# A change to a kernel

A Trainium2 kernel in Tile. Each change is traced through the code before it is run; then its result is given, and at the end why.

## The inputs

From the reference program:

~~~python
kernel_name = 'mk_xattn_seq_d4_seqx_r8_71b4a1'
~~~

The reference program's inputs, by name, type and shape:

~~~text
x: float32 [8, 256, 128]
ctx_512: float32 [8, 64, 64]
mask_BxSxS_ik0: int32 [8, 256, 256]
mask_Bx1xS2_if1: int32 [8, 1, 64]
L0_xattn_Wq: float32 [128, 128]
L0_xattn_Wk: float32 [128, 64]
L0_xattn_Wv: float32 [128, 64]
L0_xattn_Wo: float32 [128, 128]
L0_xattn_gate_w1: float32 [64, 192]
L0_xattn_gate_b1: float32 [64]
L0_xattn_gate_w2: float32 [1, 64]
L0_xattn_gate_b2: float32 [1]
L0_xattn_ent_w: float32 [1, 128]
L0_xattn_ent_b: float32 [1]
L0_xattn_ln_scale: float32 [128]
L0_xattn_ln_bias: float32 [128]
L0_xattn_mem_pos_embed: float32 [1, 64, 128]
L1_xattn_Wq: float32 [128, 128]
L1_xattn_bq: float32 [128]
L1_xattn_Wk: float32 [64, 128]
L1_xattn_bk: float32 [128]
L1_xattn_Wv: float32 [64, 128]
L1_xattn_bv: float32 [128]
L1_xattn_Wo: float32 [128, 128]
L1_xattn_bo: float32 [128]
L2_xattn_norm_g: float32 [128]
L2_xattn_norm_b: float32 [128]
L2_xattn_sa_kv: float32 [6, 128, 2048]
L2_xattn_sa_q: float32 [6, 128, 1024]
L2_xattn_sa_ow: float32 [6, 1024, 128]
L2_xattn_sa_ob: float32 [6, 128]
L2_xattn_ca_kv: float32 [6, 64, 2048]
L2_xattn_ca_q: float32 [6, 128, 1024]
L2_xattn_ca_ow: float32 [6, 1024, 128]
L2_xattn_ca_ob: float32 [6, 128]
L2_xattn_ff_w1: float32 [6, 128, 512]
L2_xattn_ff_b1: float32 [6, 512]
L2_xattn_ff_w2: float32 [6, 512, 128]
L2_xattn_ff_b2: float32 [6, 128]
L2_xattn_pre_g: float32 [6, 128]
L2_xattn_pre_b: float32 [6, 128]
L3_xattn_Wq: float32 [128, 128]
L3_xattn_bq: float32 [128]
L3_xattn_Wk: float32 [64, 128]
L3_xattn_bk: float32 [128]
L3_xattn_Wv: float32 [64, 128]
L3_xattn_bv: float32 [128]
L3_xattn_gamma: float32 [128]
L3_xattn_beta: float32 [128]
~~~

## The kernel

This version passes the check below. Parts that the changes do not touch are left out, as marked.

~~~python
from contextlib import ExitStack
import concourse.bass as bass
import concourse.tile as tile
from concourse import mybir
from concourse.masks import make_identity
from concourse._compat import with_exitstack
F32 = mybir.dt.float32
I32 = mybir.dt.int32
BF16 = mybir.dt.bfloat16
AF = mybir.ActivationFunctionType
ALU = mybir.AluOpType
AX = mybir.AxisListType
PSUM = bass.MemoryType.PSUM
P = 128
B, S, D = 8, 256, 128
M, DM = 64, 64
NL, H, HD, FF = 6, 16, 64, 512
HC = H * HD // P
NT = B * S // P
QT = S // P
BIG = 1.0e30
@with_exitstack
def tile_xattn_stack(ctx: ExitStack, tc: tile.TileContext, io, out: bass.AP):
    nc = tc.nc
    const = ctx.enter_context(tc.tile_pool(name="const", bufs=1))
    wpool = ctx.enter_context(tc.tile_pool(name="wpool", bufs=1))
    act = ctx.enter_context(tc.tile_pool(name="act", bufs=2))
    small = ctx.enter_context(tc.tile_pool(name="small", bufs=4))
    heap = ctx.enter_context(tc.tile_pool(name="heap", bufs=1))
    psum = ctx.enter_context(tc.tile_pool(name="psum", bufs=4, space=PSUM))
    counter = [0]
    def uniq(base):
        counter[0] += 1
        return f"{base}_{counter[0]}"
    def two_banks(base):
        return psum.tile([P, 1024], F32, tag="ps", name=uniq(base))
    def one_bank(base):
        return two_banks(base)[:, :512]
    def tp_tile():
        return one_bank("tp")
    def mm_tile():
        return one_bank("mm")
    def big(tag, bufs=4, shape=(P, 1024), dtype=F32):
        return heap.tile(list(shape), dtype, tag=tag, name=uniq(tag), bufs=bufs)
    def sb(shape, tag, bufs=2, pool=None):
        return (pool or act).tile(shape, F32, tag=tag, name=uniq(tag), bufs=bufs)
    def sm(shape, tag):
        return small.tile(shape, F32, tag=tag, name=uniq(tag))
    def load_const(name, shape):
        t_ = const.tile(shape, F32, tag=name, name=name)
        nc.sync.dma_start(out=t_, in_=io[name])
        return t_
    def bcast_rows(name, parts=P):
        v = io[name]
        t_ = const.tile([parts, v.shape[0]], F32, tag=name, name=name)
        nc.sync.dma_start(out=t_, in_=v.partition_broadcast(parts))
        return t_
    def column(name):
        v = io[name]
        t_ = const.tile([v.shape[0], 1], F32, tag=name, name=name)
        nc.sync.dma_start(out=t_, in_=v.unsqueeze(1))
        return t_
    room = {
        "first": [sb([P, 4096], "eTc", 2, heap), 0],
# ... lines 65 to 68 left out
    def place(where, n, rows=P):
        whole, used = room[where]
        room[where][1] = used + n
        assert used + n <= whole.shape[-1]
        return whole[:rows, used : used + n]
    def load_into(where, name, rows, n, queue=None):
        t_ = place(where, n, rows)
        (queue or nc.sync).dma_start(out=t_, in_=io[name])
        return t_
    def bcast_into(where, name):
        t_ = place(where, D)
        nc.sync.dma_start(out=t_, in_=io[name].partition_broadcast(P))
        return t_
    ident = const.tile([P, P], F32, tag="ident", name="ident")
    make_identity(nc, ident)
    t = const.tile([P, NT, D], F32, tag="t", name="t")
    x_v = io["x"].rearrange("b (j p) d -> p (b j) d", p=P)
    ctx2 = const.tile([P, B, M], F32, tag="ctx2", name="ctx2")
# ... lines 87 to 105 left out
    mask_in = []
    for i, tag in enumerate("kkqq"):
        mask_in.append(big(tag, shape=(P, 2, QT, S), dtype=I32))
        nc.sync.dma_start(out=mask_in[i], in_=mask_v[:, 2 * i : 2 * i + 2])
    ln0_g = column("L0_ln_scale")
# ... lines 111 to 120 left out
    norm_b = column("L2_norm_b")
    pre_g = load_const("L2_pre_gT", [D, NL])
    pre_b = load_const("L2_pre_bT", [D, NL])
    ff_b1 = load_const("L2_ff_b1T", [P, NL, FF // P])
    w3q = load_const("L3_Wq", [D, D])
    w3k = load_const("L3_Wk", [DM, D])
# ... lines 127 to 132 left out
    mhalf = const.tile([P, QT], F32, tag="mhalf", name="mhalf")
    nc.gpsimd.memset(mhalf, -0.5)
    ones = const.tile([B, P], F32, tag="ones", name="ones")
    nc.gpsimd.memset(ones, 1.0)
    tiny = const.tile([B, 1], F32, tag="tiny", name="tiny")
    nc.gpsimd.memset(tiny, 1e-9)
    hmask = const.tile([P, H], F32, tag="hmask", name="hmask")
    nc.gpsimd.memset(hmask, 1.0)
    nc.gpsimd.affine_select(
        out=hmask, in_=hmask, compare_op=ALU.is_ge, fill=0.0, base=0,
        pattern=[[-8, H]], channel_multiplier=1,
    )
    nc.gpsimd.affine_select(
        out=hmask, in_=hmask, compare_op=ALU.is_ge, fill=0.0, base=7,
        pattern=[[8, H]], channel_multiplier=-1,
    )
    hmask8 = const.tile([P, 8], F32, tag="hmask8", name="hmask8")
    for r in range(2):
        rows = slice(64 * r, 64 * r + 64)
        nc.vector.tensor_copy(hmask8[rows], hmask[rows, 8 * r : 8 * r + 8])
    cmask = const.tile([P, 4], F32, tag="cmask", name="cmask")
    nc.gpsimd.memset(cmask, 1.0)
    nc.gpsimd.affine_select(
        out=cmask, in_=cmask, compare_op=ALU.is_ge, fill=0.0, base=0,
        pattern=[[-32, 4]], channel_multiplier=1,
    )
    nc.gpsimd.affine_select(
        out=cmask, in_=cmask, compare_op=ALU.is_ge, fill=0.0, base=31,
        pattern=[[32, 4]], channel_multiplier=-1,
    )
    W = {}
    def load_sa(l):
        sk = sb([D, H * HD], "w_sk", 1, wpool)
        nc.sync.dma_start(out=sk, in_=io["L2_sa_kv"][l][:, : H * HD])
        sv = sb([D, 4, 2, 2 * HD], "w_sv", 1, wpool)
        sv_v = io["L2_sa_kv"][l][:, H * HD :].rearrange("p (g a x) -> p a g x", g=2, a=4)
        for a in range(4):
            nc.sync.dma_start(out=sv[:, a], in_=sv_v[:, a])
        sq = sb([D, H * HD], "w_sq", 1, wpool)
        nc.sync.dma_start(out=sq, in_=io["L2_sa_q"][l])
        sow = sb([P, HC, D], "w_sow", 1, wpool)
        nc.sync.dma_start(out=sow, in_=io["L2_sa_ow"][l].rearrange("(c p) d -> p c d", p=P))
        ob = sb([P, D], "w_sob", 1, wpool)
        nc.sync.dma_start(out=ob, in_=io["L2_sa_ob"][l].partition_broadcast(P))
        W["sa", l] = (sk, sv, sq, sow, ob)
    def load_ca(l):
        ckv = sb([P, H * HD], "w_ckv", 1, wpool)
        for i in range(2):
            nc.sync.dma_start(
                out=ckv[DM * i : DM * i + DM],
                in_=io["L2_ca_kv"][l][:, H * HD * i : H * HD * (i + 1)],
            )
        cq = sb([D, H * HD], "w_cq", 1, wpool)
        nc.sync.dma_start(out=cq, in_=io["L2_ca_q"][l])
        cow = sb([P, HC, D], "w_cow", 1, wpool)
        nc.sync.dma_start(out=cow, in_=io["L2_ca_ow"][l].rearrange("(c p) d -> p c d", p=P))
        ob = sb([P, D], "w_cob", 1, wpool)
        nc.sync.dma_start(out=ob, in_=io["L2_ca_ob"][l].partition_broadcast(P))
        W["ca", l] = (ckv, cq, cow, ob)
    def load_ff(l):
        w1 = sb([D, FF], "w_f1", 1, wpool)
        nc.sync.dma_start(out=w1, in_=io["L2_ff_w1"][l])
        w2 = sb([P, FF // P, D], "w_f2", 1, wpool)
        nc.sync.dma_start(out=w2, in_=io["L2_ff_w2"][l].rearrange("(c p) d -> p c d", p=P))
        ob = sb([P, D], "w_fb", 1, wpool)
        nc.sync.dma_start(out=ob, in_=io["L2_ff_b2"][l].partition_broadcast(P))
        W["ff", l] = (w1, w2, ob)
    dram = ctx.enter_context(tc.tile_pool(name="dram", bufs=1, space=bass.MemoryType.DRAM))
    mask_d = dram.tile([B, S, S], BF16, tag="mask_d", name="mask_d")
    mask_dv = mask_d.rearrange("b (x q) k -> b q x k", q=32)
    def load_mask(b):
        nm = act.tile([P, S // 32, S], BF16, tag="nm", name=uniq("nm"), bufs=2)
        for a in range(4):
            nc.sync.dma_start(out=nm[32 * a : 32 * a + 32], in_=mask_dv[b])
        return nm
    nm2 = const.tile([P, B, M], BF16, tag="nm2", name="nm2")
    nc.vector.memset(nm2, 0.0)
    ones0 = const.tile([P, 32], BF16, tag="ones0", name="ones0")
    nc.vector.memset(ones0, 0.0)
    nc.vector.memset(ones0[0:1], 1.0)
    def stats(xin, eps):
        st = sm([P, QT, 6], "st")
        mv = sm([P, QT, 2], "mv")
        for j in range(QT):
            nc.vector.bn_stats(st[:, j, :], xin[:, j, :])
            nc.vector.bn_aggr(mv[:, j, :], st[:, j, :])
        ve = sm([P, QT], "ve")
        nc.gpsimd.tensor_scalar(ve, mv[:, :, 1], eps, None, ALU.add)
        rstd = sm([P, QT], "rstd")
        nc.gpsimd.tensor_tensor(rstd, ve, mhalf, ALU.pow)
        return mv, rstd
    def tt(b):
        return t[:, QT * b : QT * (b + 1), :]
    plan = {}
    def at(tick, phase, fn):
        plan.setdefault(tick, []).append((phase, fn))
    def copy_to(out_, in_, on_vector=False):
        if on_vector:
            nc.vector.tensor_copy(out_, in_)
        else:
            nc.scalar.copy(out_, in_)
    def residual(b, bias):
        tb = sb([P, QT, D], "tb", 3)
        nc.gpsimd.tensor_tensor(
            tb, tt(b), bias.unsqueeze(1).to_broadcast([P, QT, D]), ALU.add
        )
        return tb
    def values_of(b, wvo):
        ps = two_banks("mm").rearrange("p (r k x) -> p r k x", r=2, k=2)
# ... lines 242 to 251 left out
        vw = big("v", shape=(P, 2, 2, 2, D))
        nc.scalar.copy(
            vw.rearrange("p r k g d -> p (r k g d)"), ps.rearrange("p r k x -> p (r k x)")
        )
        return vw
    def plan_weights_64(tick, qt, qT, keys, values, mask, take):
        tl = {}
        def scores():
            sc = two_banks("sc").rearrange("p (q x) -> p q x", q=4)
            if mask is None:
                for i in range(4):
                    for a in range(4):
# ... lines 264 to 273 left out
                        )
                tl["sc"] = sc.rearrange("p q x -> p (q x)")
                return
            for q in range(4):
# ... lines 278 to 285 left out
                for a in range(4):
# ... lines 287 to 289 left out
                    )
            tl["sc"] = sc.rearrange("p q x -> p (q x)")
        def lower():
            sc = tl.pop("sc")
            e = big("e", shape=(P, 16, M))
            nc.scalar.copy(e.rearrange("p h k -> p (h k)"), sc)
            m = sm([P, 16], "m16")
            nc.vector.tensor_reduce(m, sc.rearrange("p (h k) -> p h k", k=M), AX.X, ALU.max)
            nc.gpsimd.tensor_tensor(
                e, e, m.unsqueeze(2).to_broadcast([P, 16, M]), ALU.subtract
            )
            tl["e"] = e
        def exps():
            nc.scalar.activation(tl["e"], tl["e"], AF.Exp)
        def divide():
            r = sm([P, 16], "r16")
            nc.vector.tensor_reduce(r, tl["e"], AX.X, ALU.add)
            nc.vector.reciprocal(r, r)
            nc.gpsimd.tensor_tensor(
                tl["e"], tl["e"], r.unsqueeze(2).to_broadcast([P, 16, M]), ALU.mult
            )
        def turn():
            e = tl.pop("e").rearrange("p (q h) (k x) -> p (h k) q x", q=4, x=32)
            eT = big("k" if mask is None else "o", shape=(P, 8, 4, 32))
            for i in range(2):
                nc.vector.transpose(eT[:, 4 * i : 4 * i + 4], e[:, 4 * i : 4 * i + 4])
            tl["eT"] = eT
        def sums_by_head():
            ps = mm_tile()
            eT, vw = tl.pop("eT"), values()
            for k in range(2):
                for j in range(4):
                    nc.tensor.matmul(
                        ps[32 * j : 32 * j + 32, :P], lhsT=vw[:, 4 * k + j, :],
                        rhs=eT[:, 2 * j + k].rearrange("p q x -> p (q x)"),
                        start=(k == 0), stop=(k == 1),
                    )
            tl["oT"] = sb([P, P], "o0", 3)
            nc.scalar.copy(tl["oT"], ps[:, :P])
        def outputs():
            ps = mm_tile()
            nc.tensor.matmul(
                ps[:, :D], lhsT=tl.pop("oT"), rhs=S0["wo"], start=True, stop=True
            )
            take(ps)
        def sums():
            ps = mm_tile()
            eT, vw = tl.pop("eT"), values()
            for s in range(8):
                g, r, k = s // 4, s // 2 % 2, s % 2
                nc.tensor.matmul(
                    ps[:, :D], lhsT=eT[:, s].rearrange("p q x -> p (q x)"),
                    rhs=vw[:, r, k, g, :], start=(s == 0), stop=(s == 7),
                )
            take(ps)
        at(tick, 1, scores)
        at(tick, 2, lower)
        at(tick + 1, 2.4, divide)
        at(tick + 2, 2.5, turn)
        if mask is None:
            at(tick + 1, 2.05, exps)
            at(tick + 3, 3.0, sums_by_head)
            at(tick + 3, 4.6, outputs)
        else:
            at(tick, 8, exps)
            at(tick + 3, 3.0, sums)
    S0 = {}
    def keys(w, out_, bias=None):
        ps = mm_tile()
        nc.tensor.matmul(
            ps, lhsT=w, rhs=ctx_all.rearrange("p b m -> p (b m)"), start=True, stop=True
        )
        if bias is None:
            nc.vector.tensor_tensor(
                out_, ps.rearrange("p (b m) -> p b m", b=B),
                posT.unsqueeze(1).to_broadcast([D, B, M]), ALU.add,
            )
        else:
            nc.vector.tensor_scalar(
                out_, ps.rearrange("p (b m) -> p b m", b=B), bias, None, ALU.add
            )
    def small_keys(where, w, bias=None):
        out_ = place(where, B * M).rearrange("p (b m) -> p b m", b=B)
        keys(w, out_, bias)
        return out_
    xT = place("first", B * S)
    gate = const.tile([P, NT], F32, tag="gate", name="gate")
    flag = const.tile([P, B], F32, tag="flag", name="flag")
    nflag = const.tile([P, B], F32, tag="nflag", name="nflag")
    cg = const.tile([64, B], F32, tag="cg", name="cg")
    def turn_x(c):
        ps = tp_tile()
        for j in range(4):
            nc.tensor.transpose(ps[:, j * P : (j + 1) * P], t[:, 4 * c + j, :], ident)
        copy_to(xT[:, c * 512 : (c + 1) * 512], ps, c % 2 == 0)
    def keys_l0():
        S0["k0T"] = small_keys("second", w0k)
    def logits():
        esel = place("second", B * B).rearrange("p (a b) -> p a b", a=B)
        nc.vector.memset(esel, 0.0)
        for b in range(B):
            nc.vector.tensor_copy(esel[:, b, b : b + 1], entw)
        lg_ps = mm_tile()
        for b in range(B):
            nc.tensor.matmul(
                lg_ps[:B, :S], lhsT=esel[:, b, :], rhs=xT[:, b * S : (b + 1) * S],
                start=(b == 0), stop=(b == B - 1),
            )
        S0["lg"] = [big("e")]
        lg, aw, law = (S0["lg"][0][:B, i * S : (i + 1) * S] for i in range(3))
        nc.vector.tensor_scalar(lg, lg_ps[:B, :S], entb, None, ALU.add)
        lmax = sm([B, 1], "lmax")
        nc.vector.tensor_reduce(lmax, lg, AX.X, ALU.max, negate=True)
        lsum = sm([B, 1], "lsum")
        nc.scalar.activation(aw, lg, AF.Exp, bias=lmax, accum_out=lsum)
        nc.vector.reciprocal(lsum, lsum)
        nc.vector.tensor_scalar(aw, aw, lsum, None, ALU.mult)
        S0["lg"] += [aw, law]
    def entropy():
        _, aw, law = S0.pop("lg")
        nc.scalar.activation(law, aw, AF.Ln, bias=tiny)
        nc.vector.tensor_mul(law, law, aw)
        nent = sm([B, 1], "lmax")
        nc.vector.tensor_reduce(nent, law, AX.X, ALU.add)
        read = sm([B, 1], "read")
        nc.vector.tensor_scalar(read, nent, -1.0, None, ALU.is_lt)
        S0["rdiag"] = sm([B, B], "rdiag")
        nc.vector.tensor_scalar(S0["rdiag"], ident[:B, :B], read, None, ALU.mult)
    def pool_context():
        S0["pooled"] = sm([DM, B], "pooled")
        nc.vector.tensor_reduce(S0["pooled"], ctx_all, AX.X, ALU.add)
        nc.vector.tensor_scalar(S0["pooled"], S0["pooled"], 1.0 / M, None, ALU.mult)
    def gate_context():
        cg_ps = mm_tile()
        nc.tensor.matmul(cg_ps[:64, :B], lhsT=w1b, rhs=S0["pooled"], start=True, stop=True)
        nc.vector.tensor_scalar(cg, cg_ps[:64, :B], b1g, None, ALU.add)
    def gate_inputs():
        S0["h"] = []
        for half in range(2):
            ps = two_banks("mm")
            for i in range(2):
                c = 2 * half + i
                nc.tensor.matmul(
                    ps[:64, i * 512 : (i + 1) * 512], lhsT=w1a,
                    rhs=xT[:, c * 512 : (c + 1) * 512], start=True, stop=True,
                )
            S0["h"].append(ps)
    def gate_hidden():
        S0["hs"] = [big("k"), big("k")]
        for b in range(B):
            h = S0["hs"][b // 4][:64, (b % 4) * S : (b % 4 + 1) * S]
            ps = S0["h"][b // 4][:64, (b % 4) * S : (b % 4 + 1) * S]
            nc.scalar.activation(h, ps, AF.Sigmoid, bias=cg[:, b : b + 1])
            nc.vector.scalar_tensor_tensor(h, ps, cg[:, b : b + 1], h, ALU.add, ALU.mult)
    def gates():
        ps = mm_tile()
        for n in range(NT):
            nc.tensor.matmul(
                ps[:, n : n + 1], lhsT=S0["hs"][n // 8][:64, (n % 8) * P : (n % 8 + 1) * P],
                rhs=w2g, start=True, stop=True,
            )
        nc.scalar.activation(gate, ps[:, :NT], AF.Sigmoid, bias=b2g)
    def flags():
        ps = mm_tile()
        nc.tensor.matmul(ps[:, :B], lhsT=ones, rhs=S0["rdiag"], start=True, stop=True)
        nc.vector.tensor_copy(flag, ps[:, :B])
        nc.vector.tensor_scalar(nflag, flag, -1.0, 1.0, ALU.mult, ALU.add)
    def turn_outputs():
        perm = place("first", P)
        nc.gpsimd.tensor_copy(
            perm.rearrange("p (j a f) -> p j a f", j=4, a=4),
            ident.rearrange("p (a j f) -> p j a f", j=4, a=4),
        )
        ps = mm_tile()
        nc.tensor.matmul(ps[:, :D], lhsT=perm, rhs=w0o, start=True, stop=True)
        S0["wo"] = place("first", D)
        nc.vector.tensor_copy(S0["wo"], ps[:, :D])
    def fold_l1():
        scale = float(D) ** -0.5
        k1T = S0["k1T"] = small_keys("third", w1k, b1k)
        tps = tp_tile()
        nc.tensor.transpose(tps[:, :P], w1q, ident)
        wqT = place("second", P)
        nc.scalar.mul(wqT, tps[:, :P], scale)
        S0["wqT"] = wqT
    def fold_l1_keys():
        scale = float(D) ** -0.5
        k1T, wqT = S0["k1T"], S0["wqT"]
        ps = mm_tile()
        nc.tensor.matmul(
            ps, lhsT=wqT, rhs=k1T.rearrange("p b m -> p (b m)"), start=True, stop=True
        )
        S0["K1q"] = place("third", B * M).rearrange("p (b m) -> p b m", b=B)
        nc.scalar.copy(S0["K1q"].rearrange("p b m -> p (b m)"), ps)
        S0["bqb"] = place("fourth", P)
        nc.vector.tensor_scalar(S0["bqb"], b1q.to_broadcast([P, P]), scale, None, ALU.mult)
    def fold_l1_values():
        tps = tp_tile()
        nc.tensor.transpose(tps[:, :DM], w1v, ident[:DM, :DM])
        wvT = place("second", DM)
        nc.scalar.copy(wvT, tps[:, :DM])
        bvb = place("second", P)
        nc.vector.tensor_copy(bvb, b1v.to_broadcast([P, P]))
        S0["wvT"], S0["bvb"] = wvT, bvb
    def fold_l1_outputs():
        wvT, bvb = S0["wvT"], S0["bvb"]
        ps = two_banks("mm")
        nc.tensor.matmul(ps[:DM, :D], lhsT=wvT, rhs=w1o, start=True, stop=True)
        nc.tensor.matmul(ps[:, 512 : 512 + D], lhsT=bvb, rhs=w1o, start=True, stop=True)
        wvo = place("second", D)
        bvo = place("second", D)
        nc.scalar.copy(wvo[:DM], ps[:DM, :D])
        nc.scalar.copy(bvo, ps[:, 512 : 512 + D])
        S0["wvo1"], S0["bvo"] = wvo, bvo
    def values_l1():
        ps = two_banks("mm")
        for j in range(QT):
            for b in range(B):
# ... lines 508 to 510 left out
                )
        S0["VW1"] = sb([P, B, D], "AT", 1, heap)
        nc.vector.tensor_tensor(
            S0["VW1"], ps.rearrange("p (b d) -> p b d", b=B),
            S0["bvo"].unsqueeze(1).to_broadcast([P, B, D]), ALU.add,
        )
    def mask_keys():
        mi = big("q", dtype=I32)
        mi = mi[0:1, : B * M].rearrange("p (b m) -> p b m", b=B)
        nc.sync.dma_start(out=mi, in_=io["mask_Bx1xS2_if1"].rearrange("b o m -> o b m"))
        nc.vector.tensor_scalar(nm2[0:1], mi, 0.0, -BIG, ALU.is_equal, ALU.mult)
    mask_bf = []
    def mask(i):
        if i % 2 == 0:
            mask_bf.append(big("v", shape=(P, 4, QT, S), dtype=BF16))
        nc.vector.tensor_scalar(
            mask_bf[i // 2][:, 2 * (i % 2) : 2 * (i % 2) + 2], mask_in[i], 0.0, -BIG,
            ALU.is_equal, ALU.mult,
        )
    def store_masks():
        for i in range(2):
            nc.sync.dma_start(
                out=mask_d[4 * i : 4 * i + 4].rearrange("b (h p) k -> p b h k", p=P),
                in_=mask_bf[i],
            )
    def plan_start():
        at(-4, 0, lambda: turn_x(0))
        at(-4, 1, keys_l0)
        at(-4, 2, pool_context)
        for c in range(1, 4):
            at(0, 3.1 + 0.1 * c, lambda c=c: turn_x(c))
        at(0, 3.6, gate_context)
        at(1, 3.0, gate_inputs)
        at(1, 3.1, gate_hidden)
        at(1, 3.2, turn_outputs)
        for i in range(4):
            at(1, 8.5, lambda i=i: mask(i))
        at(1, 8.6, store_masks)
        at(2, 3.4, gates)
        at(2, 3.6, logits)
        at(3, 4, entropy)
        at(3, 4.1, fold_l1)
        at(4, 4, flags)
        at(4, 4.1, fold_l1_keys)
        at(5, 4, fold_l1_values)
        at(6, 4, fold_l1_outputs)
        at(7, 4, values_l1)
        at(16, 6, mask_keys)
    def plan_l0(b, T):
        st = {}
        def queries():
            ps = mm_tile()
            nc.tensor.matmul(
                ps[:, :S], lhsT=w0q, rhs=xT[:, b * S : (b + 1) * S], start=True, stop=True
            )
            st["q"] = sb([P, QT, D], "xn", 3).rearrange("p a d -> p (a d)")
            nc.scalar.mul(st["q"], ps[:, :S], 8.0 ** -0.5)
        def spread_keys():
            st["k"] = big("q", shape=(D, 8, M))
            nc.gpsimd.tensor_tensor(
                st["k"], S0["k0T"][:, b].unsqueeze(1).to_broadcast([D, 8, M]),
                hmask8.unsqueeze(2).to_broadcast([D, 8, M]), ALU.mult,
            )
        def make_values():
            ps = mm_tile()[:, : 2 * 32].rearrange("p (k x) -> p k x", k=2)
            for k in range(2):
                for a in range(4):
# ... lines 578 to 581 left out
                    )
            st["VW"] = big("v")[:, :256].rearrange("p (s x) -> p s x", x=32)
            nc.vector.tensor_tensor(
                st["VW"].rearrange("p s (a f) -> p s a f", a=4),
                ps.rearrange("p k (j f) -> p (k j) f", j=4).unsqueeze(2).to_broadcast(
                    [P, 8, 4, 8]
                ),
                cmask.unsqueeze(1).unsqueeze(3).to_broadcast([P, 8, 4, 8]), ALU.mult,
            )
        def add(qt, ps):
            if qt == 0:
                st["y"] = sb([P, QT, D], "y")
            n = QT * b + qt
            nc.vector.scalar_tensor_tensor(
                st["y"][:, qt, :], ps[:, :D], gate[:, n : n + 1], t[:, n, :], ALU.mult, ALU.add
            )
        def moments():
            mv, rstd = stats(st["y"], 1e-5)
            nm = sm([P, QT], "nm")
            nc.gpsimd.tensor_tensor(nm, mv[:, :, 0], rstd, ALU.mult)
            st["nm"], st["rstd"] = sm([P, QT], "nm0"), rstd
            nc.gpsimd.tensor_scalar(st["nm"], nm, -1.0, None, ALU.mult)
        def normal():
            y = st["y"]
            for j in range(QT):
                nc.scalar.activation(
                    y[:, j, :], y[:, j, :], AF.Identity, scale=st["rstd"][:, j : j + 1],
                    bias=st["nm"][:, j : j + 1],
                )
            st["kept"] = sb([P, QT, D], "tb", 3)
            nc.scalar.mul(st["kept"], tt(b), nflag[:, b : b + 1])
        def scaled():
            ps = tp_tile()
            y = st.pop("y")
            for j in range(QT):
                nc.tensor.transpose(ps[:, j * P : (j + 1) * P], y[:, j, :], ident)
            st["yT"] = sb([D, S], "tT", 5)
            nc.scalar.activation(st["yT"], ps[:, :S], AF.Identity, scale=ln0_g, bias=ln0_b)
        def mix():
            ps = tp_tile()
            yT = st.pop("yT")
            for j in range(QT):
                nc.tensor.transpose(
                    ps[:, j * P : (j + 1) * P], yT[:, j * P : (j + 1) * P], ident
                )
            nc.vector.scalar_tensor_tensor(
                tt(b), ps[:, :S].rearrange("p (a d) -> p a d", a=QT), flag[:, b : b + 1],
                st.pop("kept"), ALU.mult, ALU.add,
            )
        at(T - 2, 3.3, queries)
        at(T - 2, 7, spread_keys)
        at(T + 2, 3.2, make_values)
        for qt in range(QT):
            plan_weights_64(
                T + qt, qt, lambda: st["q"], lambda: st["k"], lambda: st["VW"], None,
                lambda ps, qt=qt: add(qt, ps),
            )
        at(T + 4, 6, moments)
        at(T + 5, 2.95, normal)
        at(T + 5, 4.8, scaled)
        at(T + 6, 4.7, mix)
    def plan_l1(b, T):
        st = {}
        def trans():
            ps = tp_tile()
            for j in range(QT):
                nc.tensor.transpose(ps[:, j * P : (j + 1) * P], tt(b)[:, j, :], ident)
            st["tT"] = sb([D, S], "tT", 5)
            nc.scalar.copy(st["tT"], ps[:, :S])
            st["tb"] = residual(b, b1o)
        def weights():
            sc = mm_tile()
            for j in range(QT):
                nc.tensor.matmul(
                    sc[:, j * M : (j + 1) * M], lhsT=st["tT"][:, j * P : (j + 1) * P],
                    rhs=S0["K1q"][:, b, :], start=True, stop=False,
                )
                nc.tensor.matmul(
                    sc[:, j * M : (j + 1) * M], lhsT=S0["bqb"], rhs=S0["k1T"][:, b, :],
                    start=False, stop=True,
                )
            nm = sm([P, QT], "nm1")
            nc.vector.tensor_reduce(
                nm, sc[:, :P].rearrange("p (j k) -> p j k", j=QT), AX.X, ALU.max, negate=True
            )
            st["e"] = sb([P, P], "e1")
            st["r"] = sm([P, QT], "r1")
            for j in range(QT):
                nc.scalar.activation(
                    st["e"][:, j * M : (j + 1) * M], sc[:, j * M : (j + 1) * M], AF.Exp,
                    bias=nm[:, j : j + 1], accum_out=st["r"][:, j : j + 1],
                )
        def turn():
            nc.vector.reciprocal(st["r"], st["r"])
            tps = tp_tile()
            nc.tensor.transpose(tps[:, :P], st.pop("e"), ident)
            st["eT"] = sb([P, P], "o0", 3)
            nc.scalar.copy(st["eT"], tps[:, :P])
        def values():
            ps = two_banks("mm").rearrange("p (j x) -> p j x", j=QT)
            eT = st.pop("eT")
            for j in range(QT):
                rows = slice(j * M, (j + 1) * M)
                nc.tensor.matmul(
                    ps[:, j, :D], lhsT=eT[rows, :], rhs=S0["VW1"][rows, b, :],
                    start=True, stop=True,
                )
            for j in range(QT):
                nc.vector.scalar_tensor_tensor(
                    t[:, QT * b + j, :], ps[:, j, :D], st["r"][:, j : j + 1], st["tb"][:, j, :],
                    ALU.mult, ALU.add,
                )
        for n, step in enumerate((trans, weights, turn, values)):
            at(T + n, 4.5 - 0.1 * n, step)
    def ahead(b, stats_at, normal_at, tT_at, g, bias, st, on_scalar=True):
        def moments():
            st["mv"] = sm([P, QT, 2], "mv")
            for j in range(QT):
                six = sm([P, 6], "six")
                nc.vector.bn_stats(six, tt(b)[:, j, :])
                nc.vector.bn_aggr(st["mv"][:, j, :], six)
        def scales():
            mv = st["mv"]
            ve = sm([P, QT], "ve")
            nc.gpsimd.tensor_scalar(ve, mv[:, :, 1], 1e-5, None, ALU.add)
            st["rstd"] = sm([P, QT], "rstd")
            nc.gpsimd.tensor_tensor(st["rstd"], ve, mhalf, ALU.pow)
            if on_scalar:
                nm = sm([P, QT], "nm")
                nc.gpsimd.tensor_tensor(nm, mv[:, :, 0], st["rstd"], ALU.mult)
                st["nm"] = sm([P, QT], "nm2")
                nc.gpsimd.tensor_scalar(st["nm"], nm, -1.0, None, ALU.mult)
        def normal():
            st["xn"] = sb([P, QT, D], "xn", 3)
            for j in range(QT):
                if on_scalar:
                    nc.scalar.activation(
                        st["xn"][:, j, :], tt(b)[:, j, :], AF.Identity,
                        scale=st["rstd"][:, j : j + 1], bias=st["nm"][:, j : j + 1],
                    )
                else:
                    nc.vector.tensor_scalar(
                        st["xn"][:, j, :], tt(b)[:, j, :], st["mv"][:, j, 0:1],
                        st["rstd"][:, j : j + 1], ALU.subtract, ALU.mult,
                    )
        def trans():
            ps = tp_tile()
            xn = st.pop("xn")
            for j in range(QT):
                nc.tensor.transpose(ps[:, j * P : (j + 1) * P], xn[:, j, :], ident)
            st["tT"] = sb([D, S], "tT", 5)
            nc.scalar.activation(st["tT"], ps[:, :S], AF.Identity, scale=g, bias=bias)
        at(*stats_at, moments)
        at(stats_at[0], 8.4, scales)
        at(*normal_at, normal)
        at(*tT_at, trans)
    def plan_sa(l, b, T):
        st = {"q": [], "k": [], "v": [], "oT": [], "eT": []}
        def project(w, tag, scale, c4, on_vector):
            res = big(tag, shape=(P, HC // 2, S))
            ps = two_banks("mm")
# ... lines 743 to 754 left out
        def project_v(half_):
# ... lines 756 to 767 left out
            st["v"].append(res)
        def plan_weights(tick, second, g, jj):
            tl = {}
            def scores():
# ... lines 772 to 783 left out
            def exps():
# ... lines 785 to 798 left out
                tl["e"], tl["rs"] = e, rs
            def divide():
                e, rs = tl["e"], tl["rs"]
                nc.vector.reciprocal(rs, rs)
                for i in range(4):
                    nc.gpsimd.tensor_scalar(
                        e[:, i, :], e[:, i, :], rs[:, i : i + 1], 1.0, ALU.mult, ALU.mult
                    )
            def turn():
                e = tl.pop("e")
                if len(st["eT"]) <= g:
                    st["eT"].append(sb([P, 2, 8, 8, 32], "eTc", 2, heap))
                eT = st["eT"][g]
                for r in range(2):
                    nc.vector.transpose(
                        eT[:, r, :, 2 * jj : 2 * jj + 2, :],
                        e[:, 2 * r : 2 * r + 2, :].rearrange("p j (k x) -> p k j x", x=32),
                    )
# ... lines 817 to 819 left out
            at(tick + second, 2.2 if second else 8.1, turn)
        def values(g):
            ops = [two_banks("mm").rearrange("p (a x) -> p a x", a=2) for _ in range(2)]
            for kb in range(8):
                for a in range(4):
                    for r in range(2):
                        rows = slice(32 * a, 32 * a + 32)
                        nc.tensor.matmul(
                            ops[a // 2][r * HD : (r + 1) * HD, a % 2, :S],
                            lhsT=st["v"][kb // 4][
                                rows, kb % 4, (2 * g + r) * HD : (2 * g + r + 1) * HD
                            ],
                            rhs=st["eT"][g][rows, r, kb].rearrange("p a x -> p (a x)"),
                            start=(kb == 0), stop=(kb == 7),
                        )
            oT = big("o", shape=(P, HC // 2, S))
            st["oT"].append(oT)
            for i in range(2):
                copy_to(oT[:, 2 * i : 2 * i + 2, :], ops[i][:, :, :S], i == 0)
        def out_proj():
            sow = W["sa", l][3]
            st["ps"] = mm_tile()
            for j in range(QT):
                for c in range(HC):
                    nc.tensor.matmul(
                        st["ps"][:, j * D : (j + 1) * D],
                        lhsT=st["oT"][c // 4][:, c % 4, j * P : (j + 1) * P],
                        rhs=sow[:, c, :], start=(c == 0), stop=(c == HC - 1),
                    )
        def add_out():
            nc.vector.tensor_add(
                tt(b), st.pop("ps")[:, :S].rearrange("p (a d) -> p a d", a=QT), st["tb"]
            )
        def res():
            st["tb"] = residual(b, W["sa", l][4])
        def mask():
            st["nm"] = load_mask(b)
# ... lines 857 to 872 left out
    def plan_ca_weights(l, T):
        st = {}
        W["fold", l] = st
        def turned(i):
            w = W["ca", l][i]
            z = big("o", shape=(P, 4, HC, 32))
            nc.vector.transpose(z, w.rearrange("p (c j x) -> p j c x", j=4, x=32))
            zd = dram.tile([4, 32, 4, HC * 32], F32, tag="wd", name=uniq("wd"), bufs=2)
            for j in range(4):
                nc.sync.dma_start(
                    out=zd[j].rearrange("b i x -> i b x"),
                    in_=z[:, j].rearrange("p c x -> p (c x)"),
                )
            W["cab", l, i] = zd
        def fetched(i):
            w = W["ca", l][i]
            nc.sync.dma_start(out=w, in_=W.pop(("cab", l, i)).rearrange("j b i x -> (j b) (i x)"))
            st[i] = w.rearrange("p (i c x) -> p i c x", i=4, x=32)
        def regrouped():
            st["kvT"] = big("o", shape=(P, HC, 4, 32))
            nc.gpsimd.tensor_copy(st["kvT"].rearrange("p c i x -> p i c x"), st[0])
        def folded(name, part, w, scale=None):
            def fn():
                tiles = [two_banks("mm").rearrange("p (c d) -> p c d", c=HC) for _ in range(2)]
                res = sb([P, HC, D], name, 1, heap)
                for c in range(HC):
                    for r in range(2):
# ... lines 900 to 907 left out
                for r in range(2):
                    rows = slice(r * HD, (r + 1) * HD)
                    if scale is None:
                        nc.scalar.copy(res[rows], tiles[r][rows])
                    else:
                        nc.scalar.mul(res[rows], tiles[r][rows], scale)
                st[name] = res
# ... lines 915 to 918 left out
        at(T + 1, 8.05, regrouped)
        at(T + 2, 3.6, folded("AT", 0, lambda c: st[1][:, :, c, :], HD ** -0.5))
        at(T + 3, 3.6, folded("WVO", 1, lambda c: W["ca", l][2][:, c, :]))
    keys_of = {}
    def plan_ca(l, b, T):
        st = {}
        fold = W["fold", l]
        def keys_both():
            res = [big("q", shape=(D, 4, 4, M)) for _ in range(2)]
            for g in range(2):
                ps = two_banks("mm").rearrange("p (r a x) -> p r a x", r=2, a=4)
                for a in range(4):
                    for r in range(2):
                        rows = slice(r * DM, (r + 1) * DM)
                        nc.tensor.matmul(
                            ps[:, r, a, :], lhsT=fold["AT"][rows, 4 * g + a, :],
                            rhs=ctx2[rows, b : b + 2, :].rearrange("p b m -> p (b m)"),
                            start=True, stop=True,
                        )
                for i in range(2):
                    nc.scalar.copy(
                        res[i][:, :, 2 * g : 2 * g + 2, :].rearrange("p a r k -> p r a k"),
                        ps[:, :, :, i * M : (i + 1) * M],
                    )
            keys_of[b], keys_of[b + 1] = res
        def make_values():
            st["VW"] = values_of(b, fold["WVO"])
        def res():
            st["tb"] = residual(b, W["ca", l][3])
        ahead(b, (T - 4, 6), (T - 3, 2.95), (T - 2, 2.9), norm_g, norm_b, st)
        if b % 2 == 0:
            at(T - 2, 3.7, keys_both)
        at(T + 2, 3.2, make_values)
        at(T + 2, 7, res)
        def add(qt, ps):
            nc.vector.tensor_add(t[:, QT * b + qt, :], ps[:, :D], st["tb"][:, qt, :])
        for qt in range(QT):
            plan_weights_64(
                T + qt, qt, lambda: st["tT"], lambda: keys_of[b], lambda: st["VW"],
                nm2[:, b].unsqueeze(1).to_broadcast([P, 4, M]), lambda ps, qt=qt: add(qt, ps),
            )
    def plan_ff(l, b, T, T_second):
        st = {}
        def first():
            w1 = W["ff", l][0]
            hT = big("o", shape=(P, FF // P, S))
            ps = two_banks("mm")
            for c in range(FF // P):
                nc.tensor.matmul(
                    ps[:, c * S : (c + 1) * S], lhsT=w1[:, c * P : (c + 1) * P], rhs=st["tT"],
                    start=True, stop=True,
                )
            for c in range(FF // P):
                nc.scalar.activation(
                    hT[:, c, :], ps[:, c * S : (c + 1) * S], AF.Relu, bias=ff_b1[:, l, c : c + 1]
                )
            st["hT"] = hT
            st["tb"] = residual(b, W["ff", l][2])
        def second():
            w2 = W["ff", l][1]
            ps = mm_tile()
            hT = st.pop("hT")
            for j in range(QT):
                for c in range(FF // P):
                    nc.tensor.matmul(
                        ps[:, j * D : (j + 1) * D], lhsT=hT[:, c, j * P : (j + 1) * P],
                        rhs=w2[:, c, :], start=(c == 0), stop=(c == FF // P - 1),
                    )
            nc.vector.tensor_add(
                tt(b), ps[:, :S].rearrange("p (a d) -> p a d", a=QT), st["tb"]
            )
        ahead(b, (T - 3, 6), (T - 2, 3.3), (T - 1, 2.9), pre_g[:, l : l + 1], pre_b[:, l : l + 1], st)
        at(T, 3.1, first)
        at(T_second, 3.2, second)
    out_v = out.rearrange("b (j p) d -> b p j d", p=P)
    def plan_l3(b, T):
        st = {}
        def trans():
            ps = tp_tile()
            for j in range(QT):
                nc.tensor.transpose(ps[:, j * P : (j + 1) * P], tt(b)[:, j, :], ident)
            st["tT"] = sb([D, S], "tT", 5)
            nc.scalar.copy(st["tT"], ps[:, :S])
        def project():
            ps = mm_tile()
            nc.tensor.matmul(ps[:, :S], lhsT=w3q, rhs=st.pop("tT"), start=True, stop=True)
            nc.tensor.matmul(
                ps[:M, S : S + D], lhsT=ctx2[:DM, b], rhs=w3v, start=True, stop=True
            )
            st["q"] = sb([D, S], "q1")
            nc.vector.tensor_scalar(
                st["q"], ps[:, :S], b3q, float(D) ** -0.5, ALU.add, ALU.mult
            )
            st["v"] = sb([M, D], "v1")
            nc.vector.tensor_add(st["v"], ps[:M, S : S + D], b3v)
        def weights():
            sc = mm_tile()
            nc.tensor.matmul(sc[:M, :S], lhsT=S0["k3T"][:, b], rhs=st.pop("q"), start=True, stop=True)
            nm = sm([M, 1], "nm3")
            nc.vector.tensor_reduce(nm, sc[:M, :S], AX.X, ALU.max, negate=True)
            st["e"] = sb([M, S], "tT", 5)
            st["rs"] = sm([M, 1], "rs3")
            nc.scalar.activation(st["e"], sc[:M, :S], AF.Exp, bias=nm, accum_out=st["rs"])
        def values():
            v, rs = st.pop("v"), st.pop("rs")
            nc.vector.reciprocal(rs, rs)
            nc.vector.tensor_scalar(v, v, rs, None, ALU.mult)
            ps = mm_tile()
            for j in range(QT):
                nc.tensor.matmul(
                    ps[:, j * D : (j + 1) * D], lhsT=st["e"][:, j * P : (j + 1) * P], rhs=v,
                    start=True, stop=True,
                )
            y = st["y"] = sb([P, QT, D], "y")
            nc.vector.tensor_add(y, ps[:, :S].rearrange("p (a d) -> p a d", a=QT), tt(b))
            st["norm"] = stats(y, 1e-6)
        def finish():
            y, (mv, rstd) = st.pop("y"), st.pop("norm")
            for j in range(QT):
                nc.vector.tensor_scalar(
                    y[:, j, :], y[:, j, :], mv[:, j, 0:1], rstd[:, j : j + 1],
                    ALU.subtract, ALU.mult,
                )
            nc.gpsimd.tensor_tensor(y, y, ln3_g.unsqueeze(1).to_broadcast([P, QT, D]), ALU.mult)
            nc.gpsimd.tensor_tensor(y, y, ln3_b.unsqueeze(1).to_broadcast([P, QT, D]), ALU.add)
            nc.sync.dma_start(out=out_v[b], in_=y)
        for n, step in enumerate((trans, project, weights, values, finish)):
            at(T + n, 4.5 - 0.1 * n, step)
    at(0, -1, lambda: load_sa(0))
    at(8, -1, lambda: load_ca(0))
    at(8, -0.9, lambda: load_ff(0))
    plan_start()
    for b in range(B):
        plan_l0(b, 2 * b)
        plan_l1(b, 2 * b + 7)
    T0 = 2 * B + 1
    for l in range(NL):
        T_ca = T0 + 4 * B
        T_next = T_ca + 2 * B
        for b in range(B):
            plan_sa(l, b, T0 + 4 * b)
        plan_ca_weights(l, T_ca - 6)
        for b in range(B):
            plan_ca(l, b, T_ca + 2 * b)
            T_ff = T_ca + 2 * b + 7
            plan_ff(l, b, T_ff, T_ff + (2 if l + 1 < NL else 1))
        if l > 0:
            at(T0 + 8, -1, lambda l=l: load_ff(l))
        if l + 1 < NL:
            at(T_ca + 4, -1, lambda l=l: load_sa(l + 1))
            at(T_next + 1, -1, lambda l=l: load_ca(l + 1))
        T0 = T_next
    def keys_l3():
        S0["k3T"] = sb([D, B, M], "AT", 1, heap)
        keys(w3k, S0["k3T"], b3k)
    at(T_ca + 11, 3.9, keys_l3)
    for b in range(B):
        plan_l3(b, T_ca + 2 * b + 9)
    engines = (
        mybir.EngineType.PE, mybir.EngineType.DVE, mybir.EngineType.Activation,
        mybir.EngineType.Pool,
    )
    order = mybir.DependencyInfo(mybir.DependencyClass.NoSync, mybir.DependencyReason.DATA)
    last = {}
    for tick in sorted(plan):
        for _, fn in sorted(plan[tick], key=lambda item: item[0]):
            traced = nc.cur_bb.bb.instructions
            start = len(traced)
            fn()
            for ins in nc.cur_bb.bb.instructions[start:]:
                if ins.engine not in engines:
                    continue
                if ins.engine in last:
                    tc.add_manual_dep(ins, last[ins.engine].name, order, reason="plan")
                last[ins.engine] = ins
def _layout(x):
    import numpy as np
    def T(a):
        return np.ascontiguousarray(np.asarray(a).T)
    a = {
# ... lines 1099 to 1112 left out
        "L2_pre_bT": T(x["L2_xattn_pre_b"]),
        "L2_ff_b1T": np.transpose(np.reshape(x["L2_xattn_ff_b1"], (NL, FF // P, P)), (2, 0, 1)),
    }
    for name in ("gate_b1", "gate_b2", "ent_b", "ln_scale", "ln_bias"):
# ... lines 1117 to 1125 left out
def kernel(**inputs):
    import concourse.bacc as _bacc
    import concourse.tile as _tile
    from concourse import mybir as _mybir
    from concourse.bass_utils import run_bass_kernel_spmd as _run
    nc = _bacc.Bacc("TRN2", target_bir_lowering=False, num_devices=1)
    arrays, io = {}, {}
    for name, a in _layout(inputs).items():
        arrays[f"in_{name}_dram"] = a
        io[name] = nc.dram_tensor(
            f"in_{name}_dram", a.shape, _mybir.dt.from_np(a.dtype), kind="ExternalInput"
        ).ap()
    out = nc.dram_tensor("out_0_dram", (B, S, D), F32, kind="ExternalOutput").ap()
# ... lines 1139 to 1143 left out
~~~

## The check

Each version is built for the chip and then run in the instruction-level simulator with its race detector on. The run must end, and the outputs must be finite and agree with the reference within bounds. A version can fail by a data race, a semaphore race, a deadlock, NaN or inf, wrong values, a read of memory that it has not written, or a refusal by the build. The simulator fills memory that was never written with NaN and refuses most reads of bytes that still belong to an earlier tile. Tile gives a tile its slot at its first write; tiles of one tag take their slots in the order in which the code first writes them, while other ready work may be reordered; a deadlock over slots is found when the kernel is built.

## Change 1, to the kernel above

~~~diff
--- before.py
+++ after.py
@@ -160,6 +160,8 @@
         out=cmask, in_=cmask, compare_op=ALU.is_ge, fill=0.0, base=31,
         pattern=[[32, 4]], channel_multiplier=-1,
     )
+    cones = const.tile([P, 4, 8], F32, tag="cones", name="cones")
+    nc.gpsimd.tensor_copy(cones, cmask.unsqueeze(2).to_broadcast([P, 4, 8]))
     W = {}
     def load_sa(l):
         sk = sb([D, H * HD], "w_sk", 1, wpool)
@@ -315,17 +317,22 @@
                 nc.vector.transpose(eT[:, 4 * i : 4 * i + 4], e[:, 4 * i : 4 * i + 4])
             tl["eT"] = eT
         def sums_by_head():
-            ps = mm_tile()
+            ps = two_banks("mm").rearrange("p (i x) -> p i x", i=2)
             eT, vw = tl.pop("eT"), values()
-            for k in range(2):
-                for j in range(4):
-                    nc.tensor.matmul(
-                        ps[32 * j : 32 * j + 32, :P], lhsT=vw[:, 4 * k + j, :],
-                        rhs=eT[:, 2 * j + k].rearrange("p q x -> p (q x)"),
-                        start=(k == 0), stop=(k == 1),
-                    )
+            for i in range(2):
+                for k in range(2):
+                    for j in range(4):
+                        nc.tensor.matmul(
+                            ps[32 * j : 32 * j + 32, i, :P],
+                            lhsT=cones.rearrange("p a f -> p (a f)") if i == 0
+                            else vw[:, 4 * k + j, :],
+                            rhs=eT[:, 2 * j + k].rearrange("p q x -> p (q x)"),
+                            start=(k == 0), stop=(k == 1),
+                        )
+            r = sb([P, P], "r0", 2)
+            nc.vector.reciprocal(r, ps[:, 0, :P])
             tl["oT"] = sb([P, P], "o0", 3)
-            nc.scalar.copy(tl["oT"], ps[:, :P])
+            nc.vector.tensor_tensor(tl["oT"], ps[:, 1, :P], r, ALU.mult)
         def outputs():
             ps = mm_tile()
             nc.tensor.matmul(
@@ -344,14 +351,15 @@
             take(ps)
         at(tick, 1, scores)
         at(tick, 2, lower)
-        at(tick + 1, 2.4, divide)
-        at(tick + 2, 2.5, turn)
         if mask is None:
             at(tick + 1, 2.05, exps)
-            at(tick + 3, 3.0, sums_by_head)
-            at(tick + 3, 4.6, outputs)
+            at(tick + 1, 2.5, turn)
+            at(tick + 2, 3.0, sums_by_head)
+            at(tick + 2, 4.6, outputs)
         else:
             at(tick, 8, exps)
+            at(tick + 1, 2.4, divide)
+            at(tick + 2, 2.5, turn)
             at(tick + 3, 3.0, sums)
     S0 = {}
     def keys(w, out_, bias=None):
@@ -435,7 +443,7 @@
                 )
             S0["h"].append(ps)
     def gate_hidden():
-        S0["hs"] = [big("k"), big("k")]
+        S0["hs"] = [big("o"), big("o")]
         for b in range(B):
             h = S0["hs"][b // 4][:64, (b % 4) * S : (b % 4 + 1) * S]
             ps = S0["h"][b // 4][:64, (b % 4) * S : (b % 4 + 1) * S]
@@ -555,7 +563,7 @@
         at(5, 4, fold_l1_values)
         at(6, 4, fold_l1_outputs)
         at(7, 4, values_l1)
-        at(16, 6, mask_keys)
+        at(15, 6, mask_keys)
     def plan_l0(b, T):
         st = {}
         def queries():
@@ -630,16 +638,16 @@
             )
         at(T - 2, 3.3, queries)
         at(T - 2, 7, spread_keys)
-        at(T + 2, 3.2, make_values)
+        at(T + 1, 3.2, make_values)
         for qt in range(QT):
             plan_weights_64(
                 T + qt, qt, lambda: st["q"], lambda: st["k"], lambda: st["VW"], None,
                 lambda ps, qt=qt: add(qt, ps),
             )
-        at(T + 4, 6, moments)
-        at(T + 5, 2.95, normal)
-        at(T + 5, 4.8, scaled)
-        at(T + 6, 4.7, mix)
+        at(T + 3, 6, moments)
+        at(T + 4, 2.95, normal)
+        at(T + 4, 4.8, scaled)
+        at(T + 5, 4.7, mix)
     def plan_l1(b, T):
         st = {}
         def trans():
@@ -957,7 +965,7 @@
                 T + qt, qt, lambda: st["tT"], lambda: keys_of[b], lambda: st["VW"],
                 nm2[:, b].unsqueeze(1).to_broadcast([P, 4, M]), lambda ps, qt=qt: add(qt, ps),
             )
-    def plan_ff(l, b, T, T_second):
+    def plan_ff(l, b, T, T_second, steps=None):
         st = {}
         def first():
             w1 = W["ff", l][0]
@@ -987,8 +995,9 @@
             nc.vector.tensor_add(
                 tt(b), ps[:, :S].rearrange("p (a d) -> p a d", a=QT), st["tb"]
             )
-        ahead(b, (T - 3, 6), (T - 2, 3.3), (T - 1, 2.9), pre_g[:, l : l + 1], pre_b[:, l : l + 1], st)
-        at(T, 3.1, first)
+        first_at, *steps = steps or (3.1, (T - 3, 6), (T - 2, 3.3), (T - 1, 2.9))
+        ahead(b, *steps, pre_g[:, l : l + 1], pre_b[:, l : l + 1], st)
+        at(T, first_at, first)
         at(T_second, 3.2, second)
     out_v = out.rearrange("b (j p) d -> b p j d", p=P)
     def plan_l3(b, T):
@@ -1019,10 +1028,12 @@
             st["e"] = sb([M, S], "tT", 5)
             st["rs"] = sm([M, 1], "rs3")
             nc.scalar.activation(st["e"], sc[:M, :S], AF.Exp, bias=nm, accum_out=st["rs"])
+        def divide():
+            rs = st.pop("rs")
+            nc.vector.reciprocal(rs, rs)
+            nc.vector.tensor_scalar(st["v"], st["v"], rs, None, ALU.mult)
         def values():
-            v, rs = st.pop("v"), st.pop("rs")
-            nc.vector.reciprocal(rs, rs)
-            nc.vector.tensor_scalar(v, v, rs, None, ALU.mult)
+            v = st.pop("v")
             ps = mm_tile()
             for j in range(QT):
                 nc.tensor.matmul(
@@ -1042,16 +1053,21 @@
             nc.gpsimd.tensor_tensor(y, y, ln3_g.unsqueeze(1).to_broadcast([P, QT, D]), ALU.mult)
             nc.gpsimd.tensor_tensor(y, y, ln3_b.unsqueeze(1).to_broadcast([P, QT, D]), ALU.add)
             nc.sync.dma_start(out=out_v[b], in_=y)
-        for n, step in enumerate((trans, project, weights, values, finish)):
-            at(T + n, 4.5 - 0.1 * n, step)
+        at(T, 0.5, trans)
+        at(T, 4.5, project)
+        at(T + 1, 4.3, weights)
+        at(T + 1, 8.6, divide)
+        at(T + 2, 4.2, values)
+        at(T + 3, 4.1, finish)
     at(0, -1, lambda: load_sa(0))
     at(8, -1, lambda: load_ca(0))
     at(8, -0.9, lambda: load_ff(0))
     plan_start()
     for b in range(B):
         plan_l0(b, 2 * b)
-        plan_l1(b, 2 * b + 7)
-    T0 = 2 * B + 1
+        plan_l1(b, 2 * b + 6)
+    T0 = 2 * B
+    T_end = {}
     for l in range(NL):
         T_ca = T0 + 4 * B
         T_next = T_ca + 2 * B
@@ -1061,7 +1077,18 @@
         for b in range(B):
             plan_ca(l, b, T_ca + 2 * b)
             T_ff = T_ca + 2 * b + 7
-            plan_ff(l, b, T_ff, T_ff + (2 if l + 1 < NL else 1))
+            if l + 1 < NL:
+                plan_ff(l, b, T_ff, T_ff + 2)
+            elif b < B - 2:
+                plan_ff(l, b, T_ff, T_ff + 1)
+            else:
+                T_ff -= b - B + 3
+                done = T_ca + 2 * b + 4
+                plan_ff(
+                    l, b, T_ff, T_ff + 1,
+                    (4.6, (done, 6), (done, 8.7), (T_ff, 2.9)),
+                )
+            T_end[b] = T_ff + 1
         if l > 0:
             at(T0 + 8, -1, lambda l=l: load_ff(l))
         if l + 1 < NL:
@@ -1069,11 +1096,11 @@
             at(T_next + 1, -1, lambda l=l: load_ca(l + 1))
         T0 = T_next
     def keys_l3():
-        S0["k3T"] = sb([D, B, M], "AT", 1, heap)
+        S0["k3T"] = big("k", shape=(D, B, 2 * M))[:, :, :M]
         keys(w3k, S0["k3T"], b3k)
-    at(T_ca + 11, 3.9, keys_l3)
+    at(T_ca + 6, 3.9, keys_l3)
     for b in range(B):
-        plan_l3(b, T_ca + 2 * b + 9)
+        plan_l3(b, T_end[b] + 1)
     engines = (
         mybir.EngineType.PE, mybir.EngineType.DVE, mybir.EngineType.Activation,
         mybir.EngineType.Pool,
~~~

### Trace

1. The hunks, in order.
 - `cones` [P,4,8] F32 (128 B per partition) is added in `const`, filled by GpSimd from `cmask`.
 - `sums_by_head` uses both banks of one "ps" tile, adds eight matmuls with `cones`, a reciprocal into new tag "r0" (two slots), and a DVE multiply into "o0".
 - For `mask is None`, `divide` is no longer planned, `turn` moves to tick+1 and the sums to tick+2. The masked times stay.
 - `gate_hidden` takes tag "o" instead of "k".
 - `mask_keys` moves from tick 16 to 15.
 - `plan_l0`: `make_values` moves to T+1, `moments` to T+3, `normal` and `scaled` to T+4, `mix` to T+5.
 - `plan_ff` takes optional `steps`. `plan_l3` gets a separate `divide` and packed ticks.
 - `plan_l1` starts at 2b+6, `T0` becomes 2B, and the last layer's FF and L3 are replanned through `T_end`.
 - `k3T` moves from heap tag "AT" to "k" and to T_ca+6.

2. `cones`: does it carry the right ones? `cmask[p,a]` is 1 for p in [32a, 32a+31]. `cmask.unsqueeze(2).to_broadcast([P, 4, 8])` gives `cones[p,a,f]=cmask[p,a]`, all in SBUF, which GpSimd may read. It is written at setup, before any planned tick.

3. `sums_by_head`, i=0: row 32j+8a+f becomes the sum over k and over partitions of block a of `eT[:, 2j+k]`. `turn` views e as "(q h) (k x) -> (h k) q x", so index 2j+k is head part j, key half k. Both halves make 64 keys, the sum the old `divide` took with `r16`. `VW` carries the same `cmask` layout in its 32 columns, so rows match in i=1. Since `lower` subtracts the row maximum, each sum is at least about 1 and the reciprocal is finite.

4. PSUM flags: does one `start` wipe another group? Each (i,j) has its own pair of bank and 32-partition quadrant. The Trainium skill's PSUM page says `first_mm` clears the bank on the quadrants written only, so j=1 leaves j=0 alone and k=1 accumulates. Bank i=0 holds 128 columns from 0, bank i=1 from 512. The tile was already two banks wide, so the slot size of "ps" does not grow. The multiply reads one PSUM input, `ps[:, 1, :P]`, and one SBUF input `r`, as DVE permits. "r0" adds 1 KiB; small.

5. Order inside the unmasked weights, qt=0, b=0 (tick 0): scores (0,1), lower (0,2), exps (1,2.05), turn (1,2.5), sums (2,3.0), outputs (2,4.6). `st["VW"]` is made at (1,3.2), before (2,3.0). qt=1 has sums at (3,3.0). `add` for qt=0 reads `gate` at (2,4.6); `gates` writes it at (2,3.4). That moved read still follows its write, by 1.2 phases.

6. Tags: "k" holds mask_in 0 and 1, then eT at ticks 1 and 2, then at tick 3 needs mask_in[0], whose reader `mask(0)` is at (1,8.5). The two hidden tiles now sit in "o", which has four slots; their readers, `gates`, are at (2,3.4). No cycle appears. "v": VW of b=0 at (1,3.2), two mask tiles at (1,8.5), VW of b=1 at tick 3, and b=2 at tick 5 needs a free slot; VW of b=0 is last read at (3,3.0). That frees one in time.

7. `plan_l0` tail, b=0, T=0. `moments` at (3,6): y qt=1 is written by `outputs` at (3,4.6), so both halves exist. `normal` runs at (4,2.95). It contains `nc.scalar.mul(st["kept"], tt(b), nflag[:, b : b + 1])`. Who writes `nflag` before that? Its only printed writer is `flags`: `nc.vector.tensor_scalar(nflag, flag, -1.0, 1.0, ALU.mult, ALU.add)`. The plan has `at(4, 4, flags)`, and no hunk alters that line.

8. The executor settles the trace order: `for tick in sorted(plan)` and `sorted(plan[tick], key=lambda item: item[0])`. In tick 4, phase 2.95 comes before phase 4. So `normal` of b=0 is traced before `flags`, and reads column 0 of `nflag` with no earlier write. Before the change `normal` stood at (5,2.95), one tick after (4,4); moving it by one tick crossed the writer.

9. Could tracking reorder the pair? Dependencies follow trace order, so the later write to `nflag` would be a write after read; it cannot serve the earlier read. `nflag = const.tile(...)` is the only statement in between, with no memset. The other flag, `flag`, is read in `mix` at (5,4.7), after (4,4), so only `nflag` is caught. Middle trip b=1: `normal` at (6,2.95), after `flags`. Last trip b=7: tick 18. Only b=0 fails, on every schedule.

10. Remaining places. L1: `mix` of b at 2b+5 phase 4.7, `trans` at 2b+6 phase 4.5. K1q is ready at (4,4.1) and first used at (7,4.4). VW1 is written at (7,4) and first used at (9,4.2). The bodies left out of `values_l1` and the SA functions are not guessed at.

11. Last FF: b=7 gives T_ff = T_ca+21−2 = T_ca+19, done = T_ca+18. The CA sums of qt=1 are at (T_ca+18, 3.0), moments at phase 6, scales 8.4, normal 8.7, trans (T_ca+19, 2.9), first 4.6, second (T_ca+20, 3.2), and L3 starts at T_ca+21. For b=6, T_ff is T_ca+18 and done is T_ca+16. Both chains are ordered. `big("k", shape=(D, B, 2 * M))` is 1024 columns, and its slice has the [D,B,M] shape that `keys` writes. L3 `divide` at (T+1,8.6) follows `rs` and `v`, and `values` follows at T+2.

12. Weighing: the read of `nflag` at (4,2.95) before its first write at (4,4) is certain and needs no timing chance. Its memory is unwritten, and since a tile receives its slot at the first write, the read has no valid bytes behind it. The forecast is a failure as a read of never-written memory; a NaN downstream or a build stop over the missing write would be the same fault seen elsewhere.

Verdict before the run: it reads memory that it has not written, or goes out of bounds (chance of passing: 4 in 100).

### Result

The version read memory that it had not written, or went out of bounds.

~~~text
RuntimeError: Attempt to read data for sbuf tensor nflag_185 (id: 51) accessed memory that's uninitialized
~~~

## Trying a fix

Steps 7 to 9 of the trace found this fault: the message's `nflag_185` is the `nflag` tile that `normal` of b=0 reads at (4, 2.95), while `flags` writes it at (4, 4). The numbers 185 and id 51 are only that tile's labels.

~~~diff
--- before.py
+++ after.py
@@ -559,5 +559,5 @@
         at(3, 4, entropy)
         at(3, 4.1, fold_l1)
-        at(4, 4, flags)
+        at(4, 2.9, flags)
         at(4, 4.1, fold_l1_keys)
         at(5, 4, fold_l1_values)
~~~

At (4, 2.9) `flags` precedes `normal` at 2.95 and still follows `entropy` at (3, 4), which makes `rdiag`. It holds one of four "ps" slots briefly, keeps no tile across ticks and takes no room through `place`. Later reads of `flag` and `nflag` remain behind it. The risk is a second fault in the replanned layers or left-out SA lines; the printed tags and last-layer order show none. Chance of passing: 87 in 100.

The patched version passed the check.

The run confirms the order: with `at(4, 2.9, flags)` the tile is written before `normal` of b=0 reads it, and no second fault shows; the patched version was not run on a chip. The patch cures the fault and keeps the whole change. On PE and DVE the work of `flags` now stands before the sums at (4, 3.0). No other printed place needs mending.

## Why change 1 failed

The trace order of a planned step is its tick, then its phase, by the code's sort, and a tile's first write has to be traced before any read of it. Before the change the read stood at (5, 2.95), behind `at(4, 4, flags)`; that tick protected it. A chip would be harmed too: batch 0 would be scaled by whatever bytes lie there, and `mix` adds `kept` into `t`. The chip case was not run.

The trace in hindsight. The forecast was right. Steps 7 and 8 decided it; step 9 rightly limits it to b = 0, and its b = 7 tick, 14 + 4 = 18, recounts. Step 6 holds for the tag "k": `turn` of the first two eT runs at ticks 1 and 2 and fills slots three and four, so the fifth tile, at tick 3, takes the slot of mask_in[0], a slot wait closed by the reader `mask(0)` at (1, 8.5). Step 10 leaves the SA bodies open; the patched version passes with them unchanged.

To carry over. When a step of a phase-sorted plan is moved earlier, compare its new (tick, phase) with that of the writer of each value it reads, for the first trip especially, since a one-time setup write may protect only the later trips.
